# A change to a kernel

A Trainium2 kernel in raw Bass. Each change is traced through the code before it is run; then its result is given, and at the end why.

## The inputs

From the reference program:

~~~python
kernel_name = 'mk_recurrent_d1_jaxref_r4_0fa64e'
~~~

The reference program's inputs, by name, type and shape:

~~~text
L0_attn_x: float32 [8, 512, 256]
L0_attn_Wq: float32 [256, 256]
L0_attn_Wk: float32 [256, 256]
L0_attn_Wv: float32 [256, 256]
L0_attn_Wo: float32 [256, 256]
L0_attn_Wf: float32 [16, 256]
L0_attn_delta: float32 [16]
L0_attn_norm_weight: float32 [256]
L0_ffn_gate_w: float32 [8, 256]
L0_ffn_w_gate: float32 [8, 1024, 256]
L0_ffn_w_up: float32 [8, 1024, 256]
L0_ffn_w_down: float32 [8, 256, 1024]
~~~

## The kernel

This version passes the check below. Parts that the changes do not touch are left out, as marked.

~~~python
from contextlib import ExitStack
import numpy as np
import concourse.bass as bass
from concourse import mybir
ALU = mybir.AluOpType
ACT = mybir.ActivationFunctionType
AX = mybir.AxisListType
F32 = mybir.dt.float32
F32R = mybir.dt.float32r
I32 = mybir.dt.int32
U32 = mybir.dt.uint32
P = 128
B, N, D = 8, 512, 256
H, HD = 16, 16
E, I = 8, 1024
CAP = N // E * 2
TPB = N // P
NT = B * TPB
KD = D // P
NL = E + H
NLP = 32
HH = H // KD
G4 = 4
NG = H // G4
PAIR = 2 * HD
NPAIR = H // 2
MI = I // P
BW = 2 * KD * P + D
HALF = 2
HI, LO = 0, 1
PASSES = [(HI, HI), (HI, LO), (LO, HI)]
LN_EPS, RMS_EPS = 1e-5, 1e-6
TOPK_ROUND = 8
# ... lines 34 to 37 left out
def build(nc, x, w_attn, w_logit, delta, norm_w, w_experts, out):
# ... lines 39 to 45 left out
    with ExitStack() as whole:
        def sb_in(stack):
            return lambda name, shape, dt=F32: stack.enter_context(nc.sbuf_tensor(name, shape, dt))
        def ps_in(stack):
            return lambda name, shape: stack.enter_context(nc.psum_tensor(name, shape, F32))
        def sems_in(stack):
            def make(*names):
                made = [stack.enter_context(nc.semaphore(n)) for n in names]
                return made if len(made) > 1 else made[0]
            return make
        def pair_in(stack):
            make = sems_in(stack)
# ... lines 58 to 61 left out
        ident = sb("ident", [P, P])
# ... lines 63 to 75 left out
        xg, small, y_sb = sb("xg", [P, TPB, D]), sb("small", [P, TPB * D]), sb("y_sb", [P, TPB, D])
# ... lines 77 to 91 left out
        tri, ones, after = (consts[:, n * P:(n + 1) * P] for n in range(1, 4))
# ... lines 93 to 113 left out
def normalise(nc, stage, x_tiles, xn_tiles, w_attn, w_logit, delta, norm_w, ident, tri, ones, after, delta_row,
              logits, x_all, xn_stored, stat, w_in, attn_w, attn_raw, norm_col, arena, fixed):
    stack, sb, ps, sem, pair = stage
# ... lines 117 to 121 left out
    with stack:
# ... lines 123 to 140 left out
        with nc.Block() as block:
# ... lines 142 to 154 left out
            def _(pool):
# ... lines 156 to 177 left out
                def finish_root(p):
                    r = PARTS[p]
                    pool.wait_ge(root, p + 1)
                    for k in range(2):
                        at = 10 * p + 4 * k
# ... lines 183 to 209 left out
            def _(act):
# ... lines 211 to 228 left out
                def scaled(half):
                    act.wait_ge(nw, 10)
                    for t in range(2 * half, 2 * half + 2):
                        ins = act.activation(x_all[:, t, :], x_all[:, t, :], ACT.Identity,
                                             scale=rstd[:, t:t + 1], bias=shift[:, t:t + 1])
                    ins.then_inc(xn_done, 1)
# ... lines 235 to 317 left out
            def _(pe):
                pe.wait_ge(consts, 7)
                def turn(i):
# ... lines 321 to 327 left out
                    for k in range(KD):
                        for t in range(TPB):
                            tile = b % B * TPB + t
                            mm = pe.transpose(t_ps[s][:, k, t * P:(t + 1) * P], x_all[:, tile, k * P:(k + 1) * P], ident[:, :])
                    mm.then_inc(t_done[s], 1)
                def project(b):
# ... lines 334 to 338 left out
                    for k in range(KD):
                        for t in range(TPB):
                            mm = pe.matmul(l_ps[s][t * NLP:(t + 1) * NLP, 0:P], wc[:, k, :],
                                           raw_t[b % HELD][:, k, t * P:(t + 1) * P],
                                           start=(k == 0), stop=(k == KD - 1), skip_group_check=True)
                    mm.then_inc(l_done[s], 1)
                def turn_back(b):
                    pe.wait_ge(l_read[b % 2], b // 2 + 1)
                    pe.transpose(lt_ps[:, b * TPB:(b + 1) * TPB, :].rearrange("p t n -> p (t n)"), l_sb[b % 2][:, :],
                                 ident[:, :]).then_inc(l_turned, 1)
                pe.wait_ge(wl_in, 16)
                for k in range(KD):
                    mm = pe.matmul(l_ps[1][:, P:P + NLP], ones[:, :], wl[:, k, :], start=(k == 0), stop=(k == KD - 1))
                mm.then_inc(summed, 1)
# ... lines 353 to 359 left out
def top_step(dve, topk, n, aff_t, top_val, top_at):
    r, step = n // 3, n % 3
    at = slice(r * TOPK_ROUND, (r + 1) * TOPK_ROUND)
    if n:
        dve.wait_ge(topk, n)
    if step == 0:
        dve.max(top_val[:, at], aff_t[:, :]).then_inc(topk, 1)
    elif step == 1:
        dve.max_index(top_at[:, at], top_val[:, at], aff_t[:, :]).then_inc(topk, 1)
    else:
        dve.match_replace(aff_t[:, :], top_val[:, at], aff_t[:, :], -1.0).then_inc(topk, 1)
def mixed(nc, stage, x, out, xn_dram, qk_dram, lb_tiles, s_dram, ffn_dram, w_experts, d_out, ident, tri, ones,
          after, delta_row, logits, qs0, qs1, e_row, xg, small, y_sb, x_all, xn_stored, stat,
          attn_in, attn_raw, norm_col, dec_more, dec_last, ahead, aff_t, top_val, top_at, top_idx, top_rev, batch_base, neg_lb, exp_rest, exp_tot,
          attn_w, wo_r, w_r, hid_r, xgt, topk, arena, fixed):
    stack, sb, ps, sem, pair = stage
# ... lines 376 to 378 left out
    K_PART, Q_PART = (HI, HI, LO), (HI, LO, HI)
    LOADS = 3 + 3 * 2
    SB = TPB * NG
# ... lines 382 to 388 stand in the diff
    GATE, UP, DOWN = 0, KD * P, 2 * KD * P
    ROUNDS = CAP // TOPK_ROUND
    TOP_STEPS = 3 * ROUNDS - 1
    MASKED = -1e30
# ... lines 393 to 408 stand in the diff
        if u % SB not in PLACES[place]:
            return None
        kind, later, m = PLACES[place][u % SB]
        b = u // SB + later
        return (kind, b, m) if 0 <= b < B else None
    order = {job: n for n, job in enumerate(FIRST)}
    for u in range(LAST):
        for where in PLACES:
            if job_of(where, u):
                order[job_of(where, u)] = len(order)
# ... lines 419 to 426 left out
    with stack:
# ... lines 428 to 471 left out
        up_ps = [ps(f"up_ps{s}", [P, 512]) for s in range(2)]
# ... lines 473 to 494 left out
        def a_of(t):
            return a_more if t < FREE and t % 2 else a_ps[:, :, :]
        def free_at(job):
            n = order[job]
            if n < len(FIRST):
                return max(0, n - 2)
            return n if bank_of(job) is m_ps else 0
        m_done, m_read, merge = sem("m_done"), sem("m_read"), sem("merge")
        soft, aff_exp, aff_turned = sem("soft"), sem("aff_exp"), sem("aff_turned")
        chain, a_step, lb_summed, rest_summed = pair("chain"), pair("a_step"), sem("lb_summed"), sem("rest_summed")
        tot_set, lb_turned, t_hi = sem("tot_set"), sem("lb_turned"), sem("t_hi")
        xn_done, shift_done, v_hi, v_lo = [sem(f"xn_done{b}") for b in range(B)], sem("shift_done"), sem("v_hi"), sem("v_lo")
        wo_scaled, wo_hi, wo_lo = sem("wo_scaled"), sem("wo_hi"), sem("wo_lo")
        xt_in, row_in, masked = pair("xt_in"), sem("row_in"), sem("masked")
        lb_in = [sem(f"lb_in{n}") for n in range(4)]
        st_in, qk_out, qk_th, qk_hi, lo_done = pair("st_in"), pair("qk_out"), sem("qk_th"), sem("qk_hi"), sem("lo_done")
        e_done, a_done, a_read, av_done = sem("e_done"), sem("a_done"), sem("a_read"), sem("av_done")
        row_exp, qs_done, inter_done = sem("row_exp"), sem("qs_done"), sem("inter_done")
        s_step, o_sq, o_hi, o_lo = sem("s_step"), sem("o_sq"), sem("o_hi"), sem("o_lo")
# ... lines 514 to 519 stand in the diff
                                                      sem("hl_done"), sem("dn_done"))
        r_step, x_in, s_in = sem("r_step"), sem("x_in"), sem("s_in")
        f_in, g2_done, c_step, o_done, o_out = sem("f_in"), sem("g2_done"), sem("c_step"), sem("o_done"), sem("o_out")
# ... lines 523 to 529 stand in the diff
            @block.sync
            def _(sp):
                def store_xn(b):
# ... lines 533 to 536 left out
                def load_x(b):
                    sp.wait_ge(xn_stored[b], 16)
                    sp.wait_ge(m_done, order["v", b - 2, 1] + 1)
                    for k in range(KD):
# ... lines 541 to 551 stand in the diff
                                         .broadcast_to([HH, HD, P])).then_inc(row_in, 16)
                def load_lb(n):
                    if n >= 4:
                        sp.wait_ge(e_done, 2 * n - (2 if n >= 6 else 6))
                    sp.dma_start(lb_of(n), lb_tiles[n // 2, n % 2 * HH:(n % 2 + 1) * HH, :].unsqueeze(0)
                                 .broadcast_to([P, HH, P])).then_inc(lb_here(n)[0], 16)
                def load_weights(n):
                    if n >= 2:
                        sp.wait_ge(w_lo, n - 1)
                    sp.dma_start(w_raw[n % 2][:, :], w_experts[n // MI, n % MI, :, :]).then_inc(w_in[n % 2], 16)
                def store_part(b, i):
                    n = 4 * b + i
                    sp.wait_ge(lo_done, n + 1)
                    if i == 0 and b >= 2:
                        sp.wait_ge(st_in[1], 16 * LOADS * 2 * (b - 1))
                    which, m = (K, i) if i < 2 else (Q, i - 2)
                    sp.dma_start(qk_dram[b % 2, which, :, m * P:(m + 1) * P, :].rearrange("l p n -> p l n"),
                                 f32(qk_r[n % 2][:, :, :])).then_inc(qk_out[n % 2], 16)
# ... lines 570 to 574 left out
                def load_stacks(ch):
# ... lines 576 to 584 left out
                    for g in range(3):
                        rows = qk_dram[b % 2, Q, Q_PART[g], :, cols].rearrange("(r p) n -> p r n", p=PAIR)
                        for h in range(2):
                            at = PAIR * g + HD * h
                            sp.dma_start(f32(q_st[s][at:at + HD, :, h, :]), rows[h * HD:(h + 1) * HD, :, :])\
                              .then_inc(st_in[s], 16)
                def store_s(ch):
                    sp.wait_ge(m_read, order["y", ch // TPB, ch % TPB] + 1)
# ... lines 593 to 608 left out
                def store_lb(p):
                    sp.wait_ge(lb_turned, 2 * p + 2)
                    sp.dma_start(lb_tiles.rearrange("(g t) h n -> (t h) g n", g=TPB)[:, GROUPS[p], :], lbt[p])\
                      .then_inc(d_out, 16)
                zero_rows = ffn_dram.rearrange("(p n) d -> p (n d)", p=P)
                for n in range(2):
                    load_weights(n)
                store_part(0, 0)
                store_lb(0)
                store_part(0, 1)
                sp.wait_ge(d_out, 16)
                sp.wait_ge(chain[0], CHAIN)
                for n in range(4):
                    load_lb(n)
                store_part(0, 2)
# ... lines 624 to 637 stand in the diff
                        store_xn(XN_STORES[u])
                    if u == AHEAD + 1:
                        sp.wait_ge(zero_set, 1)
                    if AHEAD + 1 <= u < AHEAD + 1 + B // 2:
# ... lines 642 to 652 stand in the diff
                        for n in range(B // 2):
                            fetch_s(n)
                    if 10 <= at <= 13 and b + 1 < B:
                        store_part(b + 1, at - 10)
                    if u % NG == 0 and u >= NG and u // NG + 1 < NT and (u // NG + 1) % TPB:
                        load_stacks(u // NG + 1)
                    if at == SB - 2 and b + 1 < B:
# ... lines 660 to 662 left out
                    if u == TS:
# ... lines 664 to 667 left out
                        sp.wait_ge(e_done, TS)
                        sp.wait_ge(m_done, order["x", E - 1, 3] + 1)
# ... lines 670 to 674 left out
                    if u == TS + 3:
                        fetch_s(B - 1)
                        sp.wait_ge(scattered, 16 * TPB * (2 * E - 1))
# ... lines 678 to 685 stand in the diff
                for n in range(F_EARLY, B):
                    sp.wait_ge(last_out[n - F_EARLY], 16)
                    fetch_f(n)
# ... lines 689 to 692 left out
            def _(pool):
# ... lines 694 to 697 left out
                def low(n):
                    pool.wait_ge(w_hi, n + 1)
                    pool.tensor_tensor(w_r[:, n % MI, LO, :], w_raw[n % 2][:, :], f32(w_r[:, n % MI, HI, :]),
                                       ALU.subtract).then_inc(w_lo, 1)
                def gather(e, half):
                    pool.wait_ge(topk, TOP_STEPS + 2)
                    if e == 0:
                        for b in range(half * TPB, (half + 1) * TPB):
                            pool.wait_ge(xn_stored[b], 16)
                    if half == 1:
                        pool.wait_ge(m_done, order["x", e, 1] + 1)
                    elif e >= 1:
                        pool.wait_ge(m_done, order["x", e - 1, 3] + 1)
                    for t in range(TPB):
                        b = half * TPB + t
# ... lines 713 to 719 stand in the diff
                    if n == 0:
                        pool.wait_ge(zeroed, 16 * B)
                    for t in range(TPB):
                        b = half * TPB + t
                        pool.indirect_dma_start(
# ... lines 725 to 727 left out
                            .then_inc(last_out[t] if n == 2 * E - 1 else scattered, 16)
                def scaled(b):
                    for t in range(b * TPB, (b + 1) * TPB):
                        ins = pool.tensor_scalar(x_all[:, t, :], x_all[:, t, :], mv[:, t, 0:1], rstd[:, t:t + 1],
                                                 ALU.subtract, ALU.mult)
                    ins.then_inc(xn_done[b], 1)
# ... lines 734 to 736 left out
                def gates_sum(p):
                    pool.wait_ge(attn_in[2], 32)
                    shape = [P, PART[p].stop - PART[p].start, H]
                    pool.tensor_tensor(z[p], logits[:, PART[p], E:NL], delta_row[:, :].unsqueeze(1).broadcast_to(shape),
# ... lines 741 to 789 left out
                for n in range(FREE // 2):
                    mask(n)
                pool.wait_ge(wo_hi, 1)
                pool.tensor_tensor(wo_r[:, LO, :, :], attn_raw[:, 3, :, :], f32(wo_r[:, HI, :, :]),
                                   ALU.subtract).then_inc(wo_lo, 1)
                for u in range(LAST):
                    n = u - AHEAD
                    if u % 2 == 0 and FREE - 2 <= u < TS - 2:
# ... lines 798 to 804 left out
                    if n % MI == 1 and n > 1:
                        scatter(n // MI - 1)
                    if u % SB == SB - 1 and u // SB + 1 < E:
                        gather(u // SB + 1, 0)
                    if u % SB == (MI if u >= SB else 11) and u // SB < E:
# ... lines 810 to 816 stand in the diff
                    pool.wait_ge(last_out[t], 16)
            @block.scalar
            def _(act):
                def evacuate(job):
                    kind, b, m = job
                    n = order[job]
                    bank = bank_of(job)
                    if kind in ("k", "q"):
                        act.wait_ge(m_done, n + 1)
                        if 1 <= n < len(FIRST):
                            act.wait_ge(m_read, n)
                        act.activation(th[:, :], bank[:, :], ACT.Tanh, scale=0.5).then_inc(qk_th, 1)
                    elif kind == "v":
                        act.wait_ge(m_done, n + 1)
                        act.activation(v_pad[:, 2 * m:2 * m + 2, :, 0:3:2, :].rearrange("p c r s d -> p (c r) s d"),
                                       bank[:, :].rearrange("p (r s d) -> p r s d", s=2, d=HD), ACT.Copy)\
                           .then_inc(m_read, 1)
                    elif kind == "x":
                        half, kk = m // 2, m % 2
                        act.wait_ge(m_done, n + 1)
# ... lines 837 to 839 left out
                        if b >= 1:
                            act.wait_ge(up_done, (b - 1) * STEPS + (half + 1) * MI)
                        act.activation(xgt[:, HI, kk, half * 512:(half + 1) * 512], bank[:, :], ACT.Copy)\
                           .then_inc(x_hi, 1)
                    elif kind == "t":
                        at = slice(m * D, (m + 1) * D)
                        act.wait_ge(m_done, n + 1)
                        act.activation(xt[b % 2][:, HI, :, at], bank[:, :].rearrange("p (k n) -> p k n", k=KD), ACT.Copy)\
                           .then_inc(t_hi, 1)
                    elif kind == "y":
                        ch = b * TPB + m
                        act.wait_ge(m_done, n + 1)
                        if ch >= 2:
                            act.wait_ge(s_out[ch % 2], 16 * (ch // 2))
                        act.activation(s_sb[ch % 2], m_ps[:, 0:D], ACT.Copy).then_inc(m_read, 1)
                def split(job):
                    kind, b, m = job
                    if kind in ("k", "q"):
                        n = 4 * b + IQ[kind, m]
                        whole = k_f if kind == "k" else qs[b % 2]
                        act.wait_ge(m_read, order[job] + 1)
                        if n >= 2:
                            act.wait_ge(qk_out[n % 2], 16 * (n // 2))
                        act.activation(qk_r[n % 2][:, HI, :], whole[:, m, :], ACT.Copy).then_inc(qk_hi, 1)
                def decays(t):
# ... lines 865 to 868 left out
                    if t >= FREE:
                        act.wait_ge(av_done, (t - (FREE if t < FREE + DECS else DECS)) // NG + 1)
# ... lines 871 to 874 left out
                    ins.then_inc(e_done, 1)
# ... lines 876 to 882 left out
                def o_halves(ch):
                    act.wait_ge(av_done, ch + 1)
                    if ch >= 1:
                        act.wait_ge(m_done, order["y", (ch - 1) // TPB, (ch - 1) % TPB] + 1)
                    act.activation(sq, o_both, ACT.Square).then_inc(o_sq, 1)
                    act.activation(ot[:, HI, :, :], o_both, ACT.Copy).then_inc(o_hi, 1)
# ... lines 889 to 894 stand in the diff
                        for b in UNDER[n]:
                            act.wait_ge(xn_stored[b], 16)
                    if e >= 1:
                        act.wait_ge(dn_done, (e - 1) * STEPS + MI + m + 1)
                    act.activation(w_r[:, m, HI, :], w_raw[n % 2][:, :], ACT.Copy).then_inc(w_hi, 1)
# ... lines 900 to 922 left out
                def scaled(b):
                    if b >= 4:
                        act.wait_ge(shift_done, 2)
                    for t in range(b * TPB, (b + 1) * TPB):
                        ins = act.activation(x_all[:, t, :], x_all[:, t, :], ACT.Identity,
                                             scale=rstd[:, t:t + 1], bias=shift[:, t:t + 1])
                    ins.then_inc(xn_done[b], 1)
                def out_weights():
# ... lines 931 to 934 left out
                    act.activation(wo_r[:, HI, :, :], attn_raw[:, 3, :, :], ACT.Copy).then_inc(wo_hi, 1)
# ... lines 936 to 947 left out
                act.activation(attn_w[:, HI, 2, :, :], attn_raw[:, 2, :, :], ACT.Copy).then_inc(v_hi, 1)
# ... lines 949 to 965 left out
                for u in range(LAST):
                    n = u - AHEAD
                    first, second = job_of("gate", u), job_of("down", u)
# ... lines 969 to 975 left out
                    if u % NG == 0 and NG <= u <= TS:
                        o_halves(u // NG - 1)
                    if u < FREE - DECS:
# ... lines 979 to 987 stand in the diff
                    if 0 <= n < XS:
                        act.wait_ge(h_done, n + 1)
                        if n == 0:
                            act.wait_ge(av_done, 2)
                        if n >= 2:
                            act.wait_ge(dn_done, n - 1)
# ... lines 994 to 1000 stand in the diff
                        split(second)
                    if u == TS + 2:
# ... lines 1003 to 1006 left out
                for f in range(B):
# ... lines 1008 to 1011 left out
                    elif f >= 2:
# ... lines 1013 to 1015 left out
            def _(dve):
                def evacuate(job):
                    kind, b, m = job
                    n = order[job]
                    bank = bank_of(job)
                    if kind in ("k", "q"):
                        whole = k_f if kind == "k" else qs[b % 2]
                        dve.wait_ge(qk_th, 4 * b + IQ[kind, m] + 1)
                        dve.scalar_tensor_tensor(out=whole[:, m, :], in0=th[:, :], scalar=1.0, in1=bank[:, :],
# ... lines 1025 to 1030 stand in the diff
                            out=kds[m % 2].rearrange("p k (h d) -> p k h d", d=HD),
                            in0=m_ps[:, 0:D].rearrange("p (k h d) -> p k h d", k=KD, d=HD), scalar=0.5,
                            in1=spread(exp_rest[:, b * TPB + m, :].rearrange("p (k h) -> p k h", k=KD), HD),
                            op0=ALU.mult, op1=ALU.mult)\
                           .then_inc(m_read, 1)
                    elif kind == "u":
                        advance(b, m, n)
                    elif kind == "x":
                        half, kk = m // 2, m % 2
                        dst = slice(half * 512, (half + 1) * 512)
                        dve.wait_ge(x_hi, 4 * b + m + 1)
                        dve.tensor_tensor(xgt[:, LO, kk, dst], bank[:, :], f32(xgt[:, HI, kk, dst]), ALU.subtract)\
                           .then_inc(m_read, 1)
                    elif kind == "t":
                        at = slice(m * D, (m + 1) * D)
                        dve.wait_ge(t_hi, 2 * (b - 1) + m + 1)
                        dve.tensor_tensor(xt[b % 2][:, LO, :, at], bank[:, :].rearrange("p (k n) -> p k n", k=KD),
                                          f32(xt[b % 2][:, HI, :, at]), ALU.subtract).then_inc(m_read, 1)
                    elif kind == "top":
                        dve.wait_ge(m_done, n + 1)
                        dve.wait_ge(base_set, 1)
                        dve.wait_ge(chain[1], 1)
                        dve.tensor_copy(qs1[:, 0, 4 * B * E:8 * B * E], m_ps[:, 0:4 * B * E]).then_inc(m_read, 1)
                        dve.wait_ge(m_read, n + 1)
# ... lines 1055 to 1066 left out
                def advance(b, c, n):
                    pairs = block_mask[:, :, :, :].rearrange("p j s d -> p (j s d)").unsqueeze(1).broadcast_to([P, KD, P])
                    new = m_ps[:, 0:D].rearrange("p (k n) -> p k n", k=KD)
                    at = 3 * b + c
                    dve.wait_ge(m_done, n + 1)
                    dve.wait_ge(inter_done, at)
                    if c == 0:
                        dve.tensor_tensor(state, new, pairs, ALU.mult).then_inc(m_read, 1)
# ... lines 1075 to 1078 left out
                    dve.wait_ge(m_read, order["u", b, c - 1] + 1)
# ... lines 1080 to 1103 left out
                def gated(n):
                    e, half = n // HALVES, n % HALVES
# ... lines 1106 to 1115 left out
                def combine(f):
# ... lines 1117 to 1121 left out
                    for t in range(TPB):
                        at = slice(t * D, (t + 1) * D)
# ... lines 1124 to 1142 left out
                def scaled(b):
                    for t in range(b * TPB, (b + 1) * TPB):
                        ins = dve.tensor_scalar(x_all[:, t, :], x_all[:, t, :], mv[:, t, 0:1], rstd[:, t:t + 1],
                                                ALU.subtract, ALU.mult)
                    ins.then_inc(xn_done[b], 1)
# ... lines 1148 to 1153 left out
                dve.tensor_tensor(aff, router, spread(peak[:, :], E), ALU.subtract).then_inc(soft, 1)
# ... lines 1155 to 1179 left out
                for u in range(LAST):
# ... lines 1181 to 1188 left out
                    if 0 <= n < XS:
                        dve.wait_ge(up_done, n + 1)
                        dve.wait_ge(t_done, n + 1)
                        dve.tensor_tensor(up_ps[n % 2][:, :], sg[:, :], up_ps[n % 2][:, :], ALU.mult).then_inc(h_done, 1)
# ... lines 1193 to 1198 left out
                    if 0 <= n < XS:
                        dve.wait_ge(hh_done, n + 1)
                        dve.tensor_tensor(hid_r[n % 2][:, LO, :], up_ps[n % 2][:, :], f32(hid_r[n % 2][:, HI, :]),
                                          ALU.subtract).then_inc(hl_done, 1)
                    if u % NG == 0 and NG <= u <= TS:
                        dve.wait_ge(o_hi, u // NG)
# ... lines 1205 to 1211 stand in the diff
                    if second:
                        evacuate(second)
                        split(second)
# ... lines 1215 to 1219 left out
                gated(2 * E - 1)
# ... lines 1221 to 1223 left out
            def _(pe):
                def make(job):
                    kind, b, m = job
                    bank = bank_of(job)
                    if free_at(job):
                        pe.wait_ge(m_read, free_at(job))
                    if kind in ("k", "q"):
                        if kind == "k" and m == 0 and b >= 1:
                            pe.wait_ge(m_read, order["t", b, 1] + 1)
                        sec = 0 if kind == "q" else 1
                        for j, (wp, xp) in enumerate(PASSES):
                            for kk in range(KD):
                                mm = pe.matmul(bank[:, :], attn_w[:, wp, sec, kk, m * P:(m + 1) * P], xt[b % 2][:, xp, kk, :],
                                               start=(j == 0 and kk == 0),
                                               stop=(j == len(PASSES) - 1 and kk == KD - 1))
                    elif kind == "t":
                        if b >= 2:
                            pe.wait_ge(xt_in[b % 2], 16 * KD * (b // 2))
                        for kk in range(KD):
                            for t in range(2 * m, 2 * m + 2):
                                x = f32(xt[b % 2][:, LO, kk, t * P:(t + 1) * P]) if b >= 2 else \
                                    x_all[:, b * TPB + t, kk * P:(kk + 1) * P]
                                mm = pe.transpose(m_ps[:, (2 * kk + t % 2) * P:(2 * kk + t % 2 + 1) * P], x, ident[:, :])
                    elif kind == "v":
                        if b == 0:
                            pe.wait_ge(v_lo, 1)
                        for c in range(2):
                            at = slice((2 * m + c) * P, (2 * m + c + 1) * P)
                            for j, (xp, wp) in enumerate(PASSES):
                                for kk in range(KD):
                                    mm = pe.matmul(bank[:, c * D:(c + 1) * D], xt[b % 2][:, xp, kk, at], attn_w[:, wp, 2, kk, :],
                                                   start=(c == 0 and j == 0 and kk == 0),
                                                   stop=(j == len(PASSES) - 1 and kk == KD - 1), skip_group_check=True)
                    elif kind == "kt":
                        for kk in range(KD):
                            mm = pe.transpose(m_ps[:, kk * P:(kk + 1) * P], k_f[:, kk, m * P:(m + 1) * P], ident[:, :])
                    elif kind == "u":
                        for kk in range(KD):
                            for j in range(G4):
                                rows = slice(PAIR * j, PAIR * (j + 1))
                                mm = pe.matmul(m_ps[rows, kk * P:(kk + 1) * P], kds[m % 2][:, kk, rows],
                                               v_pad[:, m, kk * G4:(kk + 1) * G4, 0:3:2, :], start=(kk == 0),
                                               stop=True, skip_group_check=True)
                    elif kind == "x":
                        half, kk = m // 2, m % 2
# ... lines 1269 to 1275 stand in the diff
                        pe.wait_ge(o_lo, b * TPB + m + 1)
                        if b == 0 and m == 0:
                            pe.wait_ge(wo_lo, 1)
                        for j, (xp, wp) in enumerate(PASSES):
                            for kk in range(KD):
                                mm = pe.matmul(m_ps[:, 0:D], ot[:, xp, kk, :], wo_r[:, wp, kk, :], start=(j == 0 and kk == 0),
                                               stop=(j == len(PASSES) - 1 and kk == KD - 1))
                    elif kind == "top":
                        pe.wait_ge(topk, TOP_STEPS + 1)
                        pe.transpose(m_ps[:, 0:P], top_rev[:, :], ident[:, :])
                        mm = pe.transpose(m_ps[:, P:2 * P], top_idx[:, :], ident[:, :])
                    mm.then_inc(m_done, 1)
                def scores(t):
# ... lines 1289 to 1293 left out
                    if t >= 2:
                        pe.wait_ge(a_read, t if t >= FREE else t - 1)
                    for j in range(G4 // 2):
                        r = g * G4 // 2 + j
                        mm = pe.matmul(a_of(t)[:, 2 * j:2 * j + 2, :], k_st[ch % 2][:, r, :], q_st[ch % 2][:, r, :, :],
                                       start=(j == 0), stop=True, skip_group_check=True)
                    mm.then_inc(a_done, 1)
                def squares(ch):
                    pe.wait_ge(sq_added, ch + 1)
                    for j in range(G4):
                        mm = pe.matmul(o_ps[PAIR * j:PAIR * (j + 1), D + ch:D + ch + 1], sq[:, 0, PAIR * j:PAIR * (j + 1)],
                                       one_col[:, :], start=True, stop=True, skip_group_check=True)
                    mm.then_inc(sq_summed, 1)
                def values(ch):
                    b, c = ch // TPB, ch % TPB
                    pe.wait_ge(m_read, order["v", b, c // 2] + 1)
# ... lines 1310 to 1312 left out
                    if c >= 1:
                        pe.wait_ge(m_read, order["u", b, c - 1] + 1)
                        pe.wait_ge(qs_done, b + 1)
                        for k in range(KD):
                            for j in range(G4):
                                mm = pe.matmul(o_ps[PAIR * j:PAIR * (j + 1), k * P:(k + 1) * P],
# ... lines 1319 to 1321 left out
                        mm.then_inc(inter_done, 1)
                    pe.wait_ge(a_read, NG * (ch + 1))
                    for kk in range(KD):
                        for late in range(2):
                            for j in range(G4):
                                h = (kk * G4 + j) * 2 + late
                                pads = v_pad[:, c, kk * G4 + j, :, :].rearrange("p a d -> p (a d)")
                                mm = pe.matmul(o_ps[PAIR * j:PAIR * (j + 1), kk * P:(kk + 1) * P],
                                               pads[:, late * HD:late * HD + PAIR],
                                               dec_of(NG * ch + h // G4)[:, h % G4, :],
                                               start=(c == 0 and kk == 0 and late == 0), stop=(late == 1),
                                               skip_group_check=True)
# ... lines 1334 to 1350 stand in the diff
                    gate_up(n, GATE, g_ps).then_inc(g_done, 1)
                def up(n):
                    if n >= 2:
                        pe.wait_ge(hl_done, n - 1)
                    gate_up(n, UP, up_ps[n % 2]).then_inc(up_done, 1)
                def down(n):
                    p, m = n % 2, n % MI
                    pe.wait_ge(hl_done, n + 1)
                    if n == 0:
                        pe.wait_ge(lb_turned, 4)
                        pe.wait_ge(a_read, FREE)
                    for j in range(TPB):
                        if m == 0 and j % 2 == 0 and n >= MI:
                            pe.wait_ge(y_read, 2 * (n // MI - 1) + j // 2 + 1)
                        for q, (a, b) in enumerate(PASSES):
                            mm = pe.matmul(y_ps[:, j, :], hid_r[p][:, a, j * P:(j + 1) * P], w_r[:, m, b, DOWN:DOWN + D],
                                           start=(m == 0 and q == 0 and j % 2 == 0),
                                           stop=(m == MI - 1 and q == len(PASSES) - 1), skip_group_check=True)
                    mm.then_inc(dn_done, 1)
                def sums(p):
# ... lines 1371 to 1380 left out
                    for g in range(GROUPS[p].start, GROUPS[p].stop):
                        mm = pe.transpose(lbt_ps[:, g, :], lb[:, g * 8:(g + 1) * 8, :].rearrange("p t h -> p (t h)"),
                                          ident[:, :])
                    mm.then_inc(lb_turned, 1)
                make(FIRST[0])
                pe.wait_ge(soft, 5)
                for c in range(2):
                    mm = pe.transpose(aff_ps[:, c * P:(c + 1) * P], kd[:, c * P:(c + 1) * P], ident[:, :])
                mm.then_inc(aff_turned, 1)
                for job in FIRST[1:4]:
                    make(job)
# ... lines 1392 to 1397 stand in the diff
                    first, second = job_of("gate", u), job_of("down", u)
                    if 0 <= n < XS:
                        gate(n)
                    if first:
                        make(first)
# ... lines 1403 to 1406 left out
                    if job_of("values", u):
                        make(job_of("values", u))
# ... lines 1409 to 1413 left out
                    if 1 <= n <= XS:
                        down(n - 1)
                    if second:
                        make(second)
# ... lines 1418 to 1449 left out
~~~

## The check

Each version is built for the chip and then run in the instruction-level simulator with its race detector on. The run must end, and the outputs must be finite and agree with the reference within bounds. A version can fail by a data race, a semaphore race, a deadlock, NaN or inf, wrong values, a read of memory that it has not written, or a refusal by the build. The simulator fills memory that was never written with NaN and refuses most reads of bytes that still belong to an earlier tile.

## Change 1, to the kernel above

~~~diff
--- before.py
+++ after.py
@@ -382,7 +382,7 @@
     HALVES = B // TPB
     STEPS = HALVES * MI
     AHEAD = 8
-    XN_STORES = {3: 4, 5: 5, 8: 6, 10: 7}
+    XN_STORES = {3: 4, 7: 5, 8: 6, 10: 7}
     UNDER = {2: (0,), 3: (0, 1), 4: (2, 3), 5: (3, 4), 6: (5, 6), 7: (6, 7)}
     TS, XS = B * SB, E * STEPS
     LAST = AHEAD + XS + 1
@@ -393,16 +393,16 @@
     DECS = 5
     FREE = 8
     F_EARLY = TPB
-    BESIDE_JOB = (3, 2, 2, 9, 0)
-    FIRST = [("k", 0, 0), ("k", 0, 1), ("q", 0, 0), ("q", 0, 1), ("v", 0, 0), ("v", 0, 1)]
+    BESIDE_JOB = (3, 2, 2, 4, 0, 5)
+    FIRST = [("k", 0, 0), ("k", 0, 1), ("q", 0, 0), ("q", 0, 1), ("v", 0, 0), ("v", 0, 1), ("kt", 0, 0)]
     AFTER_GATE = {0: ("kt", 0, 0), 1: ("v", 0, 1), 2: ("kt", 0, 1), 3: ("x", 0, 0), 4: ("t", 1, 0), 6: ("x", 0, 1), 7: ("kt", 0, 2),
                   8: ("t", 1, 1), 9: ("k", 1, 0), 10: ("k", 1, 1), 11: ("q", 1, 0), 12: ("q", 1, 1), 13: ("v", 1, 0),
                   14: ("x", 0, 2), 15: ("x", 0, 3)}
     AFTER_VALUES = {4: ("u", 0, 0), 8: ("u", 0, 1), 12: ("u", 0, 2)}
     AFTER_DOWN = {1: ("y", -1, 3), 5: ("y", 0, 0), 9: ("y", 0, 1), 14: ("y", 0, 2)}
     PLACES = {"gate": AFTER_GATE, "values": AFTER_VALUES, "down": AFTER_DOWN}
-    SPECIAL = {("gate", 1): None, ("gate", 3): None, ("down", 0): ("top", 0, 0), ("gate", 6): None,
-               ("down", 6): ("x", 0, 0), ("gate", 7): ("x", 0, 1), ("down", 7): ("kt", 0, 2)}
+    SPECIAL = {("gate", 0): ("top", 0, 0), ("gate", 1): None, ("gate", 3): None, ("down", 4): ("x", 0, 0),
+               ("gate", 5): ("x", 0, 1), ("gate", 6): None}
     def job_of(place, u):
         if (place, u) in SPECIAL:
             return SPECIAL[place, u]
@@ -514,6 +514,7 @@
         s_out, sq_added, sq_summed = pair("s_out"), sem("sq_added"), sem("sq_summed")
         zero_set, zeroed, base_set = sem("zero_set"), sem("zeroed"), sem("base_set")
         w_in, w_hi, w_lo = pair("w_in"), sem("w_hi"), sem("w_lo")
+        first_in = [sem(f"first_in{t}") for t in range(TPB)]
         gathered, x_hi, scattered, y_read = sem("gathered"), sem("x_hi"), sem("scattered"), sem("y_read")
         g_done, sg_done, t_done = sem("g_done"), sem("sg_done"), sem("t_done")
         up_done, h_done, hh_done, hl_done, dn_done = (sem("up_done"), sem("h_done"), sem("hh_done"),
@@ -523,7 +524,7 @@
         f_in = [sem(f"f_in{b}") for b in range(B)]
         last_out = [sem(f"last_out{t}") for t in range(TPB)]
         def block_of(u):
-            m = u % SB - 2 if u >= SB else u - 5
+            m = u % SB - 2 if u >= SB else u - 2 if u < 4 else u - 5 if u >= 7 else -1
             n = u // SB * MI + m
             return n if 0 <= m < MI and n < E * MI else None
         with nc.Block() as block:
@@ -541,11 +542,11 @@
                         sp.dma_start(f32(xt[b % 2][:, LO, k, :]).rearrange("p (t n) -> p t n", n=P),
                                      xn_dram[b * N:(b + 1) * N, k * P:(k + 1) * P].rearrange("(t p) n -> p t n", p=P))\
                           .then_inc(xt_in[b % 2], 16)
-                def load_rows(b, halves=range(KD)):
+                def load_rows(b):
                     if b >= 1:
                         sp.wait_ge(qs_done, b)
                         sp.wait_ge(tot_set, b)
-                    for kk in halves:
+                    for kk in range(KD):
                         for c in range(TPB):
                             sp.dma_start(e_row[:, kk, c * P:(c + 1) * P],
                                          lb_tiles[b * TPB + c, kk * HH:(kk + 1) * HH, :].unsqueeze(1)
@@ -624,14 +625,15 @@
                 store_xn(2)
                 for n in range(2):
                     sp.wait_ge(qk_out[n], 16)
+                store_part(0, 3)
                 load_keys(0)
-                store_part(0, 3)
-                load_rows(0, [0])
                 store_xn(3)
                 load_stacks(0)
+                store_lb(1)
                 load_stacks(1)
-                load_rows(0, [1])
-                store_lb(1)
+                for n in range(4, 6):
+                    load_lb(n)
+                load_rows(0)
                 for u in range(LAST):
                     b, at = u // SB, u % SB
                     if u in XN_STORES:
@@ -642,11 +644,13 @@
                         for n in range(2 * (u - AHEAD - 1), 2 * (u - AHEAD - 1) + 2):
                             sp.dma_start(zero_rows[:, n * TPB * D:(n + 1) * TPB * D],
                                          y_sb[:, :, :].rearrange("p t d -> p (t d)")).then_inc(zeroed, 16)
-                    if u >= 1 and block_of(u - 1) is not None and block_of(u - 1) + 2 < E * MI:
+                    if u >= 1 and block_of(u - 1) is not None and u > 4 and block_of(u - 1) + 2 < E * MI:
                         load_weights(block_of(u - 1) + 2)
+                    if u in (6, 7):
+                        load_weights(u - 4)
                     if at == 2 and b >= 1 and b + 1 < B:
                         load_x(b + 1)
-                    if at == 6 and b + 1 < B:
+                    if at == (9 if b == 0 else 6) and b + 1 < B:
                         load_rows(b + 1)
                     if u == TS - SB + 2:
                         sp.wait_ge(m_done, order["v", B - 1, 1] + 1)
@@ -678,8 +682,6 @@
                     if TS + 3 <= u < TS + 3 + F_EARLY:
                         sp.wait_ge(dn_done, XS - MI + (u - TS - 3) + 1)
                         fetch_f(u - TS - 3)
-                    if u in (0, 2):
-                        load_lb(u // 2 + 4)
                     if u >= FREE and u % 2 == 0 and (u + 4) // 2 < 2 * NT:
                         load_lb((u + 4) // 2)
                 sp.wait_ge(dn_done, XS)
@@ -713,7 +715,7 @@
                         pool.indirect_dma_start(
                             out=xg[:, t, :], out_offset=None, in_=xn_dram[0:(half + 1) * TPB * N, :],
                             in_offset=bass.IndirectOffsetOnAxis(ap=idx_all[:, e, b:b + 1], axis=0))\
-                            .then_inc(gathered, 16)
+                            .then_inc(first_in[t] if (e, half) == (0, 0) else gathered, 16)
                 def scatter(n):
                     e, half = n // HALVES, n % HALVES
                     pool.wait_ge(y_read, 2 * n + 2)
@@ -810,7 +812,7 @@
                         gather(u // SB, 1)
                     if block_of(u) is not None:
                         low(block_of(u))
-                    if u == 5:
+                    if u == 6:
                         scaled(6)
                 scatter(2 * E - 1)
                 for t in range(TPB):
@@ -889,6 +891,8 @@
                 def weights(n):
                     e, m = n // MI, n % MI
                     act.wait_ge(w_in[n % 2], 16 * (n // 2 + 1))
+                    if n < 2:
+                        act.wait_ge(e_done, FREE)
                     if n == 1:
                         act.wait_ge(d_out, 32)
                     if n in UNDER:
@@ -979,9 +983,9 @@
                         decays(u + DECS)
                     if FREE - 1 <= u < TS - 1:
                         decays(u + 1)
-                    if u in (2, 4):
-                        scaled(3 + u // 2)
-                    if u == 3:
+                    if u == 5:
+                        scaled(5)
+                    if u == 7:
                         rows(0)
                     if first:
                         split(first)
@@ -994,7 +998,9 @@
                         act.activation(hid_r[n % 2][:, HI, :], up_ps[n % 2][:, :], ACT.Copy).then_inc(hh_done, 1)
                     if block_of(u) is not None:
                         weights(block_of(u))
-                    if u % SB == 10 and u // SB + 1 < B:
+                    if u == 2:
+                        scaled(4)
+                    if u % SB == (11 if u < SB else 10) and u // SB + 1 < B:
                         rows(u // SB + 1)
                     if second:
                         evacuate(second)
@@ -1025,6 +1031,8 @@
                                                  op0=ALU.add, op1=ALU.mult).then_inc(m_read, 1)
                     elif kind == "kt":
                         dve.wait_ge(m_done, n + 1)
+                        if n < len(FIRST):
+                            dve.wait_ge(m_read, n)
                         if b % 2 == 0 and b <= 2 and m == 0:
                             dve.wait_ge(a_step[b // 2], A_STEPS)
                         dve.scalar_tensor_tensor(
@@ -1205,7 +1213,7 @@
                         dve.tensor_tensor(ot[:, LO, :, :], o_both, f32(ot[:, HI, :, :]), ALU.subtract).then_inc(o_lo, 1)
                     if u == 9:
                         scaled(7)
-                    if u == 5:
+                    if u == 7:
                         split(FIRST[3])
                     if MI <= n < XS and n % MI == 0:
                         gated(n // MI - 1)
@@ -1269,7 +1277,15 @@
                         if b == 0 and m == 0:
                             pe.wait_ge(soft, 6)
                             pe.wait_ge(a_step[1], 5)
-                        pe.wait_ge(gathered, 16 * TPB * (2 * b + half + 1))
+                        if b == 0 and half == 0:
+                            for t in range(TPB if m == 0 else 0):
+                                pe.wait_ge(first_in[t], 16)
+                                for k in range(KD):
+                                    mm = pe.transpose(up_ps[k][:, t * P:(t + 1) * P], xg[:, t, k * P:(k + 1) * P], ident[:, :])
+                                    if t == TPB - 1:
+                                        mm.then_inc(m_done, 1)
+                            return
+                        pe.wait_ge(gathered, 16 * TPB * (2 * b + half))
                         for t in range(TPB):
                             mm = pe.transpose(bank[:, t * P:(t + 1) * P], xg[:, t, kk * P:(kk + 1) * P], ident[:, :])
                     elif kind == "y":
@@ -1334,17 +1350,22 @@
                     mm.then_inc(av_done, 1)
                 def gate_up(n, sec, bank):
                     half, m = n // MI % HALVES, n % MI
-                    for j, (a, b) in enumerate(PASSES):
+                    passes = ((HI, HI), (LO, HI), (HI, LO)) if n == 0 else PASSES
+                    for j, (a, b) in enumerate(passes):
+                        if n == 0 and sec == GATE and b == LO:
+                            pe.wait_ge(m_read, order["x", 0, 1] + 1)
                         for k in range(KD):
                             at = sec + k * P
                             mm = pe.matmul(bank[:, :], w_r[:, m, a, at:at + P], xgt[:, b, k, half * 512:(half + 1) * 512],
-                                           start=(j == 0 and k == 0), stop=(j == len(PASSES) - 1 and k == KD - 1))
+                                           start=(j == 0 and k == 0), stop=(j == len(passes) - 1 and k == KD - 1))
                     return mm
                 def gate(n):
                     e, half, m = n // STEPS, n // MI % HALVES, n % MI
                     if half == 0:
                         pe.wait_ge(w_lo, e * MI + m + 1)
-                    if m == 0:
+                    if n == 0:
+                        pe.wait_ge(x_hi, 2)
+                    elif m == 0:
                         pe.wait_ge(m_read, order["x", e, 2 * half + 1] + 1)
                     if n >= 1:
                         pe.wait_ge(t_done, n)
@@ -1392,6 +1413,7 @@
                 sums(0)
                 make(FIRST[4])
                 make(FIRST[5])
+                make(FIRST[6])
                 sums(1)
                 for u in range(LAST):
                     n = u - AHEAD
~~~

### Trace

**Step 1, the hunks in order.**
- `XN_STORES`: the store of batch 5 moves from u=5 to u=7.
- `BESIDE_JOB`: 5 entries become 6. `FIRST` gains `("kt",0,0)` as job 6. `SPECIAL`: top at gate 0, x(0,0) at down 4, x(0,1) at gate 5, kt(0,2) back at gate 7.
- `first_in`: four new semaphores.
- `block_of`: blocks 0, 1 at u=2, 3, and blocks 2 to 7 at u=7 to 12.
- SP: `load_rows` whole; prologue order changed; `load_lb(4)` and `(5)` hoisted; `load_weights(2)` and `(3)` at u=6, 7; `load_rows(1)` at u=9.
- Pool: gather(0,0) increments `first_in[t]`; `scaled(6)` at u=6.
- ACT: `weights(n<2)` waits `e_done>=8`; `scaled(4)` late in u=2, `scaled(5)` at u=5; `rows(0)` at u=7, `rows(1)` at u=11.
- DVE: a `kt` in `FIRST` waits `m_read>=n`; `split(FIRST[3])` at u=7.
- PE: x(0,0) transposes both k halves into `up_ps[0]` and `up_ps[1]`; `gate(0)` has new waits and pass order; `make(FIRST[6])` before `sums(1)`.

**Step 2, job numbering.** FIRST holds jobs 0 to 6. Then u=0 gate gives top=7; u=1 gate is None and y(-1,3) is rejected since b<0; u=2 gives kt(0,1)=8; u=3 is None; u=4 gives t(1,0)=9, u(0,0)=10, x(0,0)=11; u=5 gives x(0,1)=12, while y(0,0) at down 5 is 13. Gate 6 is None, and kt(0,2)=14. Is v(0,1) made twice? Gate 1 is None, so once. x(0,0) and x(0,1) are consecutive, which matters for step 4.

**Step 3, kt as job 6.** `free_at` gives max(0,6-2)=4, so PE waits `m_read>=4`. The rule n-2 means each FIRST job waits for the reading of job n-3, a rotation over three banks; kt writes `m_ps` directly. With job 0 in `m_ps`, jobs 3 and 6 are there too, and jobs 0 to 3 read is exactly enough. `bank_of` is left out, so this fits but is not proven.
Could `m_read` reach 4 through ACT's v(0,0) (job 4) before DVE reads job 3? v's evacuation waits only `m_done`. ACT's `split(FIRST[3])` waits `m_read>=4`; if it stands ahead of `evacuate(FIRST[4])` on ACT's in-order queue, job 4's increment comes after job 3's. That prologue (lines 949 to 965) is left out. The same split has the same ambiguity in the passing version unless that order holds, which makes it likely. This remains the main open risk.
The operand `k_f[:, :, 0:P]` was written by jobs 0 and 1, covered by 4. DVE reads kt after `m_done>=7` and the new `m_read>=6`, so its increment is the seventh; ACT supplies the v increments. The DVE call for FIRST[6] is in unseen lines; the sixth BESIDE_JOB entry fits a loop over FIRST.

**Step 4, x(0,0) and x(0,1).** For m=0, t runs 0 to 3, each waiting `first_in[t]>=16`, one DMA per semaphore. At t=3, k=0 ends `up_ps[0]` and increments `m_done` to 12; k=1 ends `up_ps[1]` and increments to 13. For m=1 the range is empty and the function returns without an increment. ACT waits 12 and then 13. When ACT reads `up_ps[0]`, PE is writing the other bank, so no bank conflict. Then DVE waits `x_hi` before reading bank 0 while ACT may read bank 1, again separate. Were both banks free? x(0,0) itself waits `soft>=6` and `a_step[1]>=5`, and PE issues it after u(0,0), which as job 10 waits `m_read>=10` in `m_ps`. y(0,0) waits `m_read>=13`, so counts stay aligned.
gather(0,1) waits `m_done>=order[x,0,1]+1`=13, reached only after all eight transposes: xg is safe.

**Step 5, gathered counts.** The first four DMAs no longer add to `gathered`. x(0,2) waits 16·4·(0+1)=64, met by gather(0,1). For b=1, half 0, the wait is 128: gather(0,1) plus gather(1,0). The shift is consistent in every later trip.

**Step 6, gate(0).** `x_hi>=2` covers `xgt` HI for k=0, 1. Passes are (HI,HI), (LO,HI), (HI,LO), with a indexing weights and b indexing x. `w_lo>=1` precedes the second. Before b=LO, PE waits `m_read>=13`. That wait also precedes `up(0)`, which overwrites `up_ps[0]`. start stays at j=0,k=0 and stop at j=2,k=1. The sums cover the same products. Closed.

**Step 7, weights.** SP prologue loads 0 and 1. `u > 4` suppresses the u=3 and u=4 loads; u=6 and u=7 load 2 and 3 after `w_lo>=1` and 2; u=8 sees block 2 and loads 4. No duplicate or gap. Block 2 on ACT at u=7 waits `w_in[0]>=32`. ACT at u=0, 1, 2 runs `decays(5..7)` before `weights(0)`, so `e_done>=8` can be met. Block 1 waits `d_out>=32`; `store_lb(1)` is in SP's prologue and needs PE's `sums(1)`, also prologue. No cycle appears.
Does an earlier write of w_r blocks 0, 1 hit something live? The new wait covers decays reads; the allocation is left out and cannot be checked further.

**Step 8, SP prologue.** `load_lb(4)` waits `e_done>=2` and `load_lb(5)` waits 4. Decays 0 to 4 must lie in ACT's prologue, since u=0 starts at decays(5). They need lb loads 0 to 2, issued earlier. `load_lb(6)` at u=8 is unchanged. `store_part(0,3)` now follows the `qk_out` waits, so `qk_out[1]>=16` can be met only by part 1. Store (0,2) on `qk_out[0]` is behind ACT's own wait of 16. Closed.

**Step 9, rows and batches.** `load_rows(0)` is in the prologue, `rows(0)` on ACT at u=7, DVE's split at u=7, `qs_done=1` before chunk 1's intermediate products. `load_rows(1)` at u=9 follows, then `rows(1)` at 11 and q(1,1) at 12. scaled(4) at u=2 precedes store 4 at u=3; scaled(5) at 5 precedes store 5 at 7; scaled(6) at 6 precedes store 6 at 8. Block 6 at u=11 waits stores 5 and 6, already issued.

**Step 10, top at gate 0.** PE now waits `topk>=48` before later work of u=0. If DVE finished top_rev inside its loop behind a score made at u=0, this would hang. DVE lines 1155 to 1179 stand before its loop and plausibly hold those steps; the lines are not shown. DVE's evacuation has its own `base_set` and `chain[1]` waits, and `sums(1)` already precedes on PE.

**Step 11, weighing.** No printed line shows a fault. The moved waits agree with the moved producers. The riskiest new access is kt's write of `m_ps` behind `m_read>=4`, closed by `return max(0, n - 2)` under the three-bank rotation and ACT's order; next is the both-bank transpose, closed by x(0,0)'s own waits `soft>=6` and `a_step[1]>=5`. The forecast is a pass, with a data race as the main alternative.

Verdict before the run: it passes the check (chance of passing: 72 in 100).

### Result

The version passed the check. It also gave the right result on a Trainium2 chip.

## Why change 1 passed

A near version failed with a semaphore race:

~~~text
SemaphoreRace: PE (I-6999) waits for semaphore $214 gathered >= 16, which can be met by Pool (I-1526) (incremented it to 16) and also by Pool (I-1535) (incremented it to 64): on hardware the wait may pass after either.
~~~

From that version to this one:

~~~diff
--- before.py
+++ after.py
@@ -515,4 +515,5 @@
         zero_set, zeroed, base_set = sem("zero_set"), sem("zeroed"), sem("base_set")
         w_in, w_hi, w_lo = pair("w_in"), sem("w_hi"), sem("w_lo")
+        first_in = [sem(f"first_in{t}") for t in range(TPB)]
         gathered, x_hi, scattered, y_read = sem("gathered"), sem("x_hi"), sem("scattered"), sem("y_read")
         g_done, sg_done, t_done = sem("g_done"), sem("sg_done"), sem("t_done")
@@ -644,5 +645,5 @@
                             sp.dma_start(zero_rows[:, n * TPB * D:(n + 1) * TPB * D],
                                          y_sb[:, :, :].rearrange("p t d -> p (t d)")).then_inc(zeroed, 16)
-                    if u >= 1 and block_of(u - 1) is not None and u > 3 and block_of(u - 1) + 2 < E * MI:
+                    if u >= 1 and block_of(u - 1) is not None and u > 4 and block_of(u - 1) + 2 < E * MI:
                         load_weights(block_of(u - 1) + 2)
                     if u in (6, 7):
@@ -715,5 +716,5 @@
                             out=xg[:, t, :], out_offset=None, in_=xn_dram[0:(half + 1) * TPB * N, :],
                             in_offset=bass.IndirectOffsetOnAxis(ap=idx_all[:, e, b:b + 1], axis=0))\
-                            .then_inc(gathered, 16)
+                            .then_inc(first_in[t] if (e, half) == (0, 0) else gathered, 16)
                 def scatter(n):
                     e, half = n // HALVES, n % HALVES
@@ -1279,5 +1280,5 @@
                         if b == 0 and half == 0:
                             for t in range(TPB if m == 0 else 0):
-                                pe.wait_ge(gathered, 16 * (t + 1))
+                                pe.wait_ge(first_in[t], 16)
                                 for k in range(KD):
                                     mm = pe.transpose(up_ps[k][:, t * P:(t + 1) * P], xg[:, t, k * P:(k + 1) * P], ident[:, :])
@@ -1285,5 +1286,5 @@
                                         mm.then_inc(m_done, 1)
                             return
-                        pe.wait_ge(gathered, 16 * TPB * (2 * b + half + 1))
+                        pe.wait_ge(gathered, 16 * TPB * (2 * b + half))
                         for t in range(TPB):
                             mm = pe.transpose(bank[:, t * P:(t + 1) * P], xg[:, t, kk * P:(kk + 1) * P], ident[:, :])
~~~

The early read of `xg` is where this change could most easily have broken. PE transposes each slice t as soon as it arrives, while `gather(0, 0)` has four indirect DMAs in flight. The near version counted them on one semaphore with `pe.wait_ge(gathered, 16 * (t + 1))`. Its message says that `gathered >= 16` can be met by Pool I-1526, which brought it to 16, and also by I-1535, which brought it to 64. These are likely the first and last gather of that group. The repair also changes `u > 3` to `u > 4`, which drops a second load of block 3 (at u=4, besides the one at u=7); the message does not concern that line.

The skill's DMA page gives the rule: sixteen engines finish independently, so increments of several DMAs can fill one count before the intended data has landed. Sixteen therefore did not prove that slice 0 was there.

The passing version uses `.then_inc(first_in[t] if (e, half) == (0, 0) else gathered, 16)` and `pe.wait_ge(first_in[t], 16)`, one semaphore per DMA. The first group no longer adds to `gathered`, so the later wait drops to `16 * TPB * (2 * b + half)`: 64 for ("x",0,2), and 128 for ("x",1,0). These waits want whole groups. `gather(1, 0)` also waits for `order["x", e - 1, 3] + 1` on `m_done`, so it cannot help fill the 64. The full-group wait protected the kernel before the change.

The trace in hindsight. The forecast was right. Step 4 decided it with "one DMA per semaphore", and step 5 recounted 64 and 128 correctly, though it checked totals without naming who could fill them early. One word in step 8 misleads: `store_part(0, 3)` does not "now" follow the `qk_out` waits, since it stood after them before the change too, and only moved ahead of `load_keys(0)`; the conclusion there holds. Step 11 ranked kt's bank first, above the semaphore split that the near run shows to be decisive. Steps 3, 8 and 10 rested on left-out lines: the three-bank rotation and ACT's order, the early decays, and DVE's top_rev before its loop. Step 7 left the `w_r` allocation open. The pass settles that none of these raised a failure in the check; it does not show the unseen lines themselves.

To carry over. When a wait for a whole group of DMAs is split into waits per DMA, check that each DMA in flight has its own semaphore, and recount every later wait on the old one.
